# Pool-engine row gathers of the neighbour sum, with a small scratch tile and a memset after each gather

A Trainium2 kernel in raw Bass, reviewed for correctness before it was run.

## The reference

~~~python
import numpy as np
import jax
import jax.numpy as jnp
def _softmax(x, axis=-1):
    return jax.nn.softmax(x, axis=axis)
def _gelu(x):
    return jax.nn.gelu(x, approximate=True)
def _silu(x):
    return jax.nn.silu(x)
def _sigmoid(x):
    return jax.nn.sigmoid(x)
def _layernorm(x, axis=-1, eps=1e-05):
    m = jnp.mean(x, axis=axis, keepdims=True)
    v = jnp.var(x, axis=axis, keepdims=True)
    return (x - m) / jnp.sqrt(v + eps)
def _scatter_add(tgt, idx, src, axis=0):
    return tgt.at[idx].add(src)
def _segment_sum(src, seg, n):
    return jax.ops.segment_sum(src, seg, n)
kernel_name = 'mk_gps_d1_gnn_r8_133619'
def setup_inputs(seed: int=0):
    np.random.seed(seed)
    _w = jnp.asarray
    def _rec_inputs():
        import jax
        import jax.numpy as jnp
        _gk = jax.random.key(seed)
        x = -0.0002117 + 1 * jax.random.normal(jax.random.fold_in(_gk, 1), (12500, 256), jnp.float32)
        _s = jax.random.randint(jax.random.fold_in(_gk, 2), (100000,), 0, 12500, jnp.int32)
        _d = jax.random.randint(jax.random.fold_in(_gk, 3), (100000,), 0, 12500, jnp.int32)
        _loop = jnp.arange(12500, dtype=jnp.int32)
        src = jnp.concatenate([_s, _d, _loop])
        dst = jnp.concatenate([_d, _s, _loop])
        _o = jnp.argsort(dst, stable=True)
        src = src[_o]
        dst = dst[_o]
        edge_weight = jax.random.uniform(jax.random.fold_in(_gk, 12), (212500,), jnp.float32, 0.0, 0.03125)
        return (x, src, dst, edge_weight)
    x, src, dst, edge_weight = _rec_inputs()
    def _L0_gnn_setup():
        import jax, jax.numpy as jnp
        import numpy as np
        N_NODES = 12500
        N_EDGES = 400000
        DIM = 256
        LEAKY_SLOPE = 0.2
        EPS = 1e-12
        key = jax.random.key(seed)
        ks = jax.random.split(key, 8)
        embeddings = jax.random.normal(ks[0], (N_NODES, DIM), dtype=jnp.float32)
        edge_src = jax.random.randint(ks[1], (N_EDGES,), 0, N_NODES, dtype=jnp.int32)
        edge_dst = jax.random.randint(ks[2], (N_EDGES,), 0, N_NODES, dtype=jnp.int32)
        edge_val = jax.random.uniform(ks[3], (N_EDGES,), dtype=jnp.float32) / 32.0
        scale = 1.0 / np.sqrt(DIM)
        W1 = jax.random.normal(ks[4], (DIM, DIM), dtype=jnp.float32) * scale
        b1 = jax.random.normal(ks[5], (DIM,), dtype=jnp.float32) * 0.01
        W2 = jax.random.normal(ks[6], (DIM, DIM), dtype=jnp.float32) * scale
        b2 = jax.random.normal(ks[7], (DIM,), dtype=jnp.float32) * 0.01
        return {'embeddings': embeddings, 'edge_src': edge_src, 'edge_dst': edge_dst, 'edge_val': edge_val, 'W1': W1, 'b1': b1, 'W2': W2, 'b2': b2}
    _L0_gnn_all = _L0_gnn_setup()
    _L0_gnn_in = {k: v for k, v in _L0_gnn_all.items() if k in ('W1', 'b1', 'W2', 'b2')}
    del _L0_gnn_all
    def _L0_mix_setup():
        import jax, jax.numpy as jnp
        import numpy as np
        MIDC = 256
        HEADS = 8
        HEADC = MIDC // HEADS
        EPS = 1e-05
        def _ln(x, gamma, beta):
            mu = jnp.mean(x, axis=-1, keepdims=True)
            var = jnp.var(x, axis=-1, keepdims=True)
            return (x - mu) * jax.lax.rsqrt(var + EPS) * gamma + beta
        key = jax.random.key(seed)
        ks = jax.random.split(key, 8)
        B, HW, C = (8, 512, MIDC)
        s = 1.0 / np.sqrt(C)
        return {'x': jax.random.normal(ks[0], (B, HW, C), jnp.float32), 'w_qkv': jax.random.normal(ks[1], (C, 3 * C), jnp.float32) * s, 'b_qkv': jnp.zeros((3 * C,), jnp.float32), 'kln_g': jnp.ones((HEADC,), jnp.float32), 'kln_b': jnp.zeros((HEADC,), jnp.float32), 'vln_g': jnp.ones((HEADC,), jnp.float32), 'vln_b': jnp.zeros((HEADC,), jnp.float32), 'w1': jax.random.normal(ks[2], (C, C), jnp.float32) * s, 'b1': jnp.zeros((C,), jnp.float32), 'w2': jax.random.normal(ks[3], (C, C), jnp.float32) * s, 'b2': jnp.zeros((C,), jnp.float32)}
    _L0_mix_all = _L0_mix_setup()
    _L0_mix_in = {k: v for k, v in _L0_mix_all.items() if k in ('w_qkv', 'b_qkv', 'kln_g', 'kln_b', 'vln_g', 'vln_b', 'w1', 'b1', 'w2', 'b2')}
    del _L0_mix_all
    def _L0_ffn_setup():
        import math
        import jax, jax.numpy as jnp
        import numpy as np
        CAPACITY_FACTOR = 1.25
        key = jax.random.key(seed)
        ks = jax.random.split(key, 5)
        B, L, D, F, E = (8, 1024, 256, 1024, 8)
        h = jax.random.normal(ks[0], (B, L, D), dtype=jnp.float32)
        gate_w = jax.random.normal(ks[1], (D, E), dtype=jnp.float32) * 0.02
        gate_b = jnp.zeros((E,), dtype=jnp.float32)
        w1 = jax.random.normal(ks[2], (E, D, F), dtype=jnp.float32) * (1.0 / math.sqrt(D))
        b1 = jnp.zeros((E, F), dtype=jnp.float32)
        w2 = jax.random.normal(ks[3], (E, F, D), dtype=jnp.float32) * (1.0 / math.sqrt(F))
        b2 = jnp.zeros((E, D), dtype=jnp.float32)
        return {'h': h, 'gate_w': gate_w, 'gate_b': gate_b, 'w1': w1, 'b1': b1, 'w2': w2, 'b2': b2}
    _L0_ffn_all = _L0_ffn_setup()
    _L0_ffn_in = {k: v for k, v in _L0_ffn_all.items() if k in ('gate_w', 'gate_b', 'w1', 'b1', 'w2', 'b2')}
    del _L0_ffn_all
    return {'x': x, 'src': src, 'dst': dst, 'edge_weight': edge_weight, 'L0_gnn_W1': _L0_gnn_in['W1'], 'L0_gnn_b1': _L0_gnn_in['b1'], 'L0_gnn_W2': _L0_gnn_in['W2'], 'L0_gnn_b2': _L0_gnn_in['b2'], 'L0_mix_w_qkv': _L0_mix_in['w_qkv'], 'L0_mix_b_qkv': _L0_mix_in['b_qkv'], 'L0_mix_kln_g': _L0_mix_in['kln_g'], 'L0_mix_kln_b': _L0_mix_in['kln_b'], 'L0_mix_vln_g': _L0_mix_in['vln_g'], 'L0_mix_vln_b': _L0_mix_in['vln_b'], 'L0_mix_w1': _L0_mix_in['w1'], 'L0_mix_b1': _L0_mix_in['b1'], 'L0_mix_w2': _L0_mix_in['w2'], 'L0_mix_b2': _L0_mix_in['b2'], 'L0_ffn_gate_w': _L0_ffn_in['gate_w'], 'L0_ffn_gate_b': _L0_ffn_in['gate_b'], 'L0_ffn_w1': _L0_ffn_in['w1'], 'L0_ffn_b1': _L0_ffn_in['b1'], 'L0_ffn_w2': _L0_ffn_in['w2'], 'L0_ffn_b2': _L0_ffn_in['b2']}
def reference(x, src, dst, edge_weight, L0_gnn_W1, L0_gnn_b1, L0_gnn_W2, L0_gnn_b2, L0_mix_w_qkv, L0_mix_b_qkv, L0_mix_kln_g, L0_mix_kln_b, L0_mix_vln_g, L0_mix_vln_b, L0_mix_w1, L0_mix_b1, L0_mix_w2, L0_mix_b2, L0_ffn_gate_w, L0_ffn_gate_b, L0_ffn_w1, L0_ffn_b1, L0_ffn_w2, L0_ffn_b2):
    import jax
    import jax.numpy as jnp
    def _L0_gnn_ref(embeddings, edge_src, edge_dst, edge_val, W1, b1, W2, b2):
        import jax, jax.numpy as jnp
        import numpy as np
        N_NODES = 12500
        N_EDGES = 400000
        DIM = 256
        LEAKY_SLOPE = 0.2
        EPS = 1e-12
        ego_emb = embeddings @ W1.T + b1
        messages = edge_val[:, None] * embeddings[edge_src]
        neighbor_emb = jax.ops.segment_sum(messages, edge_dst, num_segments=embeddings.shape[0])
        interaction_emb = neighbor_emb * embeddings
        side_emb = (neighbor_emb + interaction_emb) @ W2.T + b2
        out = ego_emb + side_emb
        out = jnp.where(out >= 0, out, LEAKY_SLOPE * out)
        norm = jnp.sqrt(jnp.sum(out * out, axis=1, keepdims=True))
        return out / jnp.maximum(norm, EPS)
    def _L0_mix_ref(x, w_qkv, b_qkv, kln_g, kln_b, vln_g, vln_b, w1, b1, w2, b2):
        import jax, jax.numpy as jnp
        import numpy as np
        MIDC = 256
        HEADS = 8
        HEADC = MIDC // HEADS
        EPS = 1e-05
        def _ln(x, gamma, beta):
            mu = jnp.mean(x, axis=-1, keepdims=True)
            var = jnp.var(x, axis=-1, keepdims=True)
            return (x - mu) * jax.lax.rsqrt(var + EPS) * gamma + beta
        B, HW, C = x.shape
        bias = x
        qkv = (x @ w_qkv + b_qkv).reshape(B, HW, HEADS, 3 * HEADC)
        qkv = qkv.transpose(0, 2, 1, 3)
        q, k, v = jnp.split(qkv, 3, axis=-1)
        k = _ln(k, kln_g, kln_b)
        v = _ln(v, vln_g, vln_b)
        kv = jnp.einsum('bhnd,bhne->bhde', k, v) / HW
        out = jnp.einsum('bhnd,bhde->bhne', q, kv)
        out = out.transpose(0, 2, 1, 3).reshape(B, HW, C)
        ret = out + bias
        h = jax.nn.gelu(ret @ w1 + b1, approximate=False)
        return h @ w2 + b2 + bias
    def _L0_ffn_ref(h, gate_w, gate_b, w1, b1, w2, b2):
        import math
        import jax, jax.numpy as jnp
        import numpy as np
        CAPACITY_FACTOR = 1.25
        B, L, D = h.shape
        E = gate_w.shape[1]
        T = B * L
        C = max(1, math.ceil(CAPACITY_FACTOR * T / E))
        x = h.reshape(T, D)
        logits = x @ gate_w + gate_b
        probs = jax.nn.softmax(logits, axis=-1)
        idx = jnp.argmax(probs, axis=-1)
        prb = jnp.take_along_axis(probs, idx[:, None], axis=1)[:, 0]
        one_hot = jax.nn.one_hot(idx, E, dtype=jnp.float32)
        pos = (jnp.cumsum(one_hot, axis=0) * one_hot).sum(-1).astype(jnp.int32) - 1
        kept = pos < C
        pos_safe = jnp.where(kept, pos, C)
        buf = jnp.zeros((E, C, D), dtype=h.dtype).at[idx, pos_safe].set(x, mode='drop')
        hmid = jax.nn.relu(jnp.einsum('ecd,edf->ecf', buf, w1) + b1[:, None, :])
        ybuf = jnp.einsum('ecf,efd->ecd', hmid, w2) + b2[:, None, :]
        pos_g = jnp.minimum(pos, C - 1)
        y_tok = ybuf[idx, pos_g] * (prb * kept)[:, None]
        y = y_tok.reshape(B, L, D)
        y = jnp.nan_to_num(y, nan=0.0, posinf=10000.0, neginf=-10000.0)
        return y
    xn = _layernorm(x, axis=-1)
    x = x + _L0_gnn_ref(xn, src, dst, edge_weight, L0_gnn_W1, L0_gnn_b1, L0_gnn_W2, L0_gnn_b2) + _L0_mix_ref(xn[None], L0_mix_w_qkv, L0_mix_b_qkv, L0_mix_kln_g, L0_mix_kln_b, L0_mix_vln_g, L0_mix_vln_b, L0_mix_w1, L0_mix_b1, L0_mix_w2, L0_mix_b2)[0]
    x = x + _L0_ffn_ref(_layernorm(x, axis=-1)[None], L0_ffn_gate_w, L0_ffn_gate_b, L0_ffn_w1, L0_ffn_b1, L0_ffn_w2, L0_ffn_b2)[0]
    return x
_drawn_inputs = setup_inputs
def setup_inputs(seed=0):
    import zlib
    import numpy as np
    out = dict(_drawn_inputs(seed))
    spreads = {'L0_mix_b_qkv': (0.0, 0.1),
     'L0_mix_kln_g': (1.0, 0.6),
     'L0_mix_kln_b': (0.0, 0.39),
     'L0_mix_vln_g': (1.0, 0.547),
     'L0_mix_vln_b': (0.0, 0.36),
     'L0_mix_b1': (0.0, 0.1),
     'L0_mix_b2': (0.0, 0.1),
     'L0_ffn_gate_b': (0.0, 0.1),
     'L0_ffn_b1': (0.0, 0.8),
     'L0_ffn_b2': (0.0, 0.8)}
    factors = {'edge_weight': 8.0, 'L0_gnn_b1': 8.0, 'L0_gnn_W2': 8.0, 'L0_gnn_b2': 8.0}
    for name, (base, spread) in spreads.items():
        noise = np.random.default_rng([zlib.crc32(name.encode()), seed]).standard_normal(out[name].shape)
        drawn = base * np.exp(spread * noise) if base else spread * noise
        out[name] = jnp.asarray(drawn.astype(out[name].dtype))
    for name, factor in factors.items():
        out[name] = (out[name] * factor).astype(out[name].dtype)
    return out
~~~

## The kernel before

This version passed the check below.

Parts that the change does not touch are left out, as marked.

~~~python
import math
from contextlib import ExitStack
import concourse.bass as bass
from concourse import mybir
F32 = mybir.dt.float32
F32R = mybir.dt.float32r
I32 = mybir.dt.int32
ALU = mybir.AluOpType
ACT = mybir.ActivationFunctionType
AX = mybir.AxisListType
P = 128
GROUP = 4
WIN = 48
HALF = 64
MARGIN = 96
STEP = 16
WIDE = 500
EPS = 1e-5
NORM_EPS = 1e-12
LEAKY = 0.2
HEADC = 32
CAPACITY_FACTOR = 1.25
def build(nc, x, src, dst, weight, dst_grouped, gnn_w1t, gnn_b1, gnn_w2t, gnn_b2,
          wqt_bq, wkv, bkv, kv_gamma, kv_beta, mix_w1, mix_b1, mix_w2, mix_b2,
          gate_w, gate_b, ffn_w1, ffn_b1, ffn_w2, ffn_b2, out, edges):
    N, D = x.shape
    H = D // P
    T = -(-N // P)
    CHUNKS = src.shape[1]
    GROUPS = CHUNKS // GROUP
    PAIRS = GROUPS // 2
    NE = gate_w.shape[1]
    FF = ffn_w1.shape[2]
    FC = FF // P
    CAP = max(1, math.ceil(CAPACITY_FACTOR * N / NE))
    SLOT_TILES = -(-CAP // P)
    TABLE = NE * SLOT_TILES
    WIDE_WINDOWS = -(-N // WIDE)
    GE = 4
    EXPERT_W = H * FF + FC * D
    HID_W = FC * GE * P
    RT = 4
    RB = 7
    ACC_W = max(WIDE_WINDOWS * WIDE, T * P, N + WIN)
    HEADS = D // HEADC
    GP, GJ = dst_grouped.shape[0], dst_grouped.shape[1] // (GROUP * P)
    assert GP * GJ == GROUPS == 2 * PAIRS and TABLE <= P and D == 2 * P
    def rows(t):
        return min(P, N - t * P)
    ctx = ExitStack()
    before_e = ExitStack()
    with ctx:
        def sb(name, shape, dt=F32):
            return ctx.enter_context(nc.sbuf_tensor(name, shape, dt))
        def sem(name):
            return ctx.enter_context(nc.semaphore(name))
        def sems(name, n):
            return [sem(f"{name}{i}") for i in range(n)]
        xn_d = nc.dram_tensor("xn_scratch", [N, D], F32).ap()
        xnt_d = nc.dram_tensor("xnt_scratch", [H, P, T * P], F32).ap()
        h2_d = nc.dram_tensor("h2_scratch", [N, D], F32).ap()
        gmin_d = nc.dram_tensor("group_min_scratch", [GROUPS], I32).ap()
        acc = before_e.enter_context(nc.sbuf_tensor("acc", [P, H, ACC_W], F32, side="right"))
        src_sb = sb("src_sb", [P, CHUNKS], I32)
        rel_sb = sb("rel_sb", [P, CHUNKS])
        wgt_sb = sb("wgt_sb", [P, CHUNKS])
        gmin_sb = sb("gmin_sb", [P, GROUPS], I32)
        gmin_cols = sb("gmin_cols", [P, GJ], I32)
        STEPS = -(-GROUPS // STEP)
        iota_win = sb("iota_win", [P, WIN])
        iota_p = sb("iota_p", [P, P])
        ident = sb("ident", [P, P])
        upper = sb("upper", [P, P])
        ones = sb("ones", [P, P])
        eps_sb = sb("eps_sb", [P, 1])
        flag_f, flag_i = sb("flag_f", [P, 1]), sb("flag_i", [1, 1], I32)
        ROW_SLOTS = 6 * GROUP
        rows_sb = sb("rows_sb", [P, ROW_SLOTS, D])
        S_SLOTS, S_GROUPS = 3, 2
        s_sb = sb("s_sb", [P, S_SLOTS, S_GROUPS * GROUP, WIN])
        SUM_SLOTS = 2
        sums = sb("sums", [HALF + WIN, SUM_SLOTS, D])
        BA = 7
        stat6 = sb("stat6", [P, 2 * BA, 6])
        stat2 = sb("stat2", [P, 2 * BA, 2])
        std = sb("std", [P, 2 * BA])
        shift = sb("shift", [P, 2 * BA])
        wsum = sb("wsum", [P, H, 2 * HEADS])
        weff = sb("weff", [P, H, D])
        beff = sb("beff", [P, H])
        w2m_sb = sb("w2m_sb", [P, H, D])
        w1g_sb = sb("w1g_sb", [P, H, D])
        w2g_sb = sb("w2g_sb", [P, H, D])
        bias_hl = sb("bias_hl", [P, 2, D])
        bkv_hl = sb("bkv_hl", [P, 2 * D])
        ones_r = sb("ones_r", [P, P])
        b1m_sb = sb("b1m_sb", [P, H])
        ss = sb("ss", [P, 2, 2 * HEADS])
        gate_sb = sb("gate_sb", [P, H, NE])
        gateb_sb = sb("gateb_sb", [P, NE])
        far_idx = sb("far_idx", [P, 1], I32)
        far_w = sb("far_w", [P, 1])
        far_at = sb("far_at", [P, WIDE_WINDOWS])
        far_steps = sb("far_steps", [P, WIDE_WINDOWS])
        e_desc = sb("e_desc", [P, NE])
        e_base = sb("e_base", [P, NE])
        gat_i = sb("gat_i", [P, TABLE], I32)
        sca_i = sb("sca_i", [P, TABLE], I32)
        fb1 = sb("fb1", [P, NE, FC])
        ids = sb("ids", [P, T])
        nil = sb("nil", [P, 1])
        CS = 2
        c_sum = sb("c_sum", [P, CS])
        c_stat6 = sb("c_stat6", [P, 6])
        c_stat2 = sb("c_stat2", [P, CS, 2])
        c_rstd = sb("c_rstd", [P, CS])
        ARENA = 10256
        arena = before_e.enter_context(nc.sbuf_tensor("arena", [P, ARENA], F32, side="right"))
        psum = [ctx.enter_context(nc.psum_tensor(f"bank{i}", [P, 512], F32)) for i in range(8)]
        taken = [0]
        def carve(*shape):
            n = math.prod(shape)
            at = taken[0]
            taken[0] += n
            assert taken[0] <= ARENA, (taken[0], ARENA)
            v = arena[:, at:at + n]
            if len(shape) == 2:
                v = v.rearrange("p (a b) -> p a b", a=shape[0])
            elif len(shape) == 3:
                v = v.rearrange("p (a b c) -> p a b c", a=shape[0], b=shape[1])
            return v
        A_SLOTS = 4
        xa = carve(A_SLOTS, BA, D)
        taken[0] = 0
        R1 = 5
        xb = carve(R1, D)
        xnt = carve(R1, H, P)
        kvn = carve(2, 2 * D)
        sq = carve(2, 2 * D)
        wkv_sb = carve(H, 2 * D)
        bkv_sb = carve(2 * D)[0:2, :]
        bias_raw = carve(3, D)[0:2]
        bias_hi = carve(2 * D)[0:2, :]
        gam_sb = carve(2 * D)
        bet_sb = carve(2 * D)
        w1m_sb = carve(H, D)
        wqt_sb = carve(H, D + 1)
        pt_sb = carve(H, D + 1)
        starts = pt_sb[:, :, :].rearrange("p h d -> p (h d)")[:, 0:STEPS * STEP].bitcast(I32)
        kv_bd = carve(H, P)
        taken[0] = 0
        XS, RS, OS = 4, 3, 4
        c_xnt = carve(XS, H, P)
        c_rows = carve(RS, 2, D)
        c_hid = carve(2, H, P)
        c_s = carve(2, H, P)
        c_gnn = carve(2, D)
        c_base = carve(2, D)
        c_out = carve(OS, 2 * D).rearrange("p s (w d) -> p s w d", w=2)
        h2t = carve(2, H, P)
        junk = carve(D)
        lgs, lg, hot, tmp = (carve(RB, NE) for _ in range(4))
        before = carve(RB + 1, NE)
        c1, prb, lo, hi = (carve(T) for _ in range(4))
        pos_i = carve(RB).bitcast(I32)
        drop = carve(RB)
        at_row = carve(RT, P)
        at_col = carve(RT, 2 * TABLE)
        in_rows = rows_sb[:, :, :].rearrange("p a d -> p (a d)")
        iota_wide = in_rows[:, 4 * D:4 * D + WIDE]
        WIDE_SLOTS = 2
        s_wide = in_rows[:, 8 * D:8 * D + WIDE_SLOTS * WIDE].rearrange("p (a b) -> p a b", a=WIDE_SLOTS)
        idf, empty = iota_p[:, 0:TABLE], ones[:, 0:TABLE]
        sprb = upper[:, 0:TABLE]
        before_e.close()
        def sb_e(name, shape):
            return ctx.enter_context(nc.sbuf_tensor(name, shape, F32, side="right"))
        w_raw = sb_e("w_raw", [P, EXPERT_W])
        w_parts = [[sb_e(f"w{i}_{part}", [P, EXPERT_W]) for part in ("hi", "lo")] for i in range(2)]
        hid = sb_e("hid", [P, 2, HID_W])
        xg_hl = sb_e("xg_hl", [P, 2, 2 * H * GE * P])
        RELU_SLOTS = 3
        relu = sb_e("relu", [P, RELU_SLOTS, GE * P])
        YS = 3
        yo = rows_sb[:, 16:16 + 2 * YS, :].rearrange("p (a b) d -> p a b d", a=YS)
        mask_sb = rows_sb[:, 12:14, :]
        clip_sb = rows_sb[:, 14:16, :]
        b2_slots = [w[:, h, :] for w in (weff, w2m_sb) for h in range(H)][0:3]
        RX = 3 * GE
        assert RX <= 12 and ROW_SLOTS == 24
        xs_slots = [rows_sb[:, i, :] for i in range(RX)]
        ld_gmin, ld_edges, ld_gbc = sem("ld_gmin"), sem("ld_edges"), sem("ld_gbc")
        x_ld, xn_st = sems("x_ld", A_SLOTS), sems("xn_st", A_SLOTS)
        wld, wld2 = sem("weights_ld"), sem("weights_ld_late")
        row_ld = sems("row_ld", ROW_SLOTS // GROUP)
        xn_ld, xnt_st = sems("xn_ld", R1), sems("xnt_st", R1)
        c_ld, cr_ld, c_st = sems("c_ld", XS), sems("cr_ld", RS), sems("c_st", OS)
        w_ld, b1_ld = sems("w_ld", 2), sem("b1_ld")
        xs_ld, y_st = sems("xs_ld", RX), sems("y_st", YS)
        pool_seq, dve_seq, act_seq = sem("pool_seq"), sem("dve_seq"), sem("act_seq")
        consts, gmin_made, acc_zeroed = sem("consts"), sem("gmin_made"), sem("acc_zeroed")
        a_stats, a_root, a_shift = sem("a_stats"), sem("a_root"), sem("a_shift")
        a_on_act, a_on_dve = sem("a_on_act"), sem("a_on_dve")
        flag_cols, flag_row, flag_done, centred = sem("flag_cols"), sem("flag_row"), sem("flag_done"), sem("centred")
        s_built, pair_mm, pair_copied = sem("s_built"), sem("pair_mm"), sem("pair_copied")
        pair_turned, grp_added = sem("pair_turned"), sem("grp_added")
        kv_turned, kv_copied, kv_mm, kv_squared = sem("kv_turned"), sem("kv_copied"), sem("kv_mm"), sem("kv_squared")
        kv_summed, kv_rooted, kv_scaled, kv_normed = sem("kv_summed"), sem("kv_rooted"), sem("kv_scaled"), sem("kv_normed")
        kv_outer = sem("kv_outer")
        fold_kv, fold_q, fold_p, fold_w, folded = sem("fold_kv"), sem("fold_q"), sem("fold_p"), sem("fold_w"), sem("folded")
        c_h_mm, c_gelu, c_summed, c_mm, c_leaky, c_based = (
            sem("c_h_mm"), sem("c_gelu"), sem("c_summed"), sem("c_mm"), sem("c_leaky"), sem("c_based"))
        c_norm, c_stats, c_root = sem("c_norm"), sem("c_stats"), sem("c_root")
        c_squared, c_comb, c_h2, c_turned, c_copied, c_logit, c_kept = (
            sem("c_squared"), sem("c_comb"), sem("c_h2"), sem("c_turned"), sem("c_copied"), sem("c_logit"), sem("c_kept"))
        far_rows, far_s, far_sum, far_done = sem("far_rows"), sem("far_s"), sem("far_sum"), sem("far_done")
        far_dve, far_pool = sem("far_dve"), sem("far_pool")
        r_iota, r_shifted, r_exp, r_hot, r_sums, r_read = (
            sem("r_iota"), sem("r_shifted"), sem("r_exp"), sem("r_hot"), sem("r_sums"), sem("r_read"))
        t_built, t_mm, t_ready, t_scatter = sem("t_built"), sem("t_mm"), sem("t_ready"), sem("t_scatter")
        w_hi_made, w_split = sem("w_hi_made"), sem("w_split")
        tr_turned, tr_hi, tr_lo = sem("tr_turned"), sem("tr_hi"), sem("tr_lo")
        l1_mm, l1_relu, l1_rest, l2_mm = sem("l1_mm"), sem("l1_relu"), sem("l1_rest"), sem("l2_mm")
        y_biased, y_scaled, y_done = sem("y_biased"), sem("y_scaled"), sem("y_done")
        def halves(w):
            return w.rearrange("(h p) f -> p h f", p=P)
        def row(v):
            return v.rearrange("(a d) -> a d", a=1)
        def everywhere(v, n):
            return row(v).broadcast_to([P, n])
        def flat2(v):
            return v.rearrange("p a b -> p (a b)")
        def by_head(v):
            return v.rearrange("p (h c) -> p h c", c=HEADC)
        batches = [range(b, min(b + BA, T)) for b in range(0, T, BA)]
        NB = len(batches)
        ACT_TILES = 4
# ... lines 238 to 261 left out
        KV_TICKS, KV_PAIRS, C_STEPS = T + 5, 56, 9
# ... lines 263 to 298 left out
        U_E = -(-SLOT_TILES // GE)
        assert U_E >= 2
        units = [(x_, j) for x_ in range(NE) for j in range(U_E)]
        K = len(units)
# ... lines 303 to 309 left out
        def xg_of(k):
            return xg_hl[:, k % 2, :].rearrange("p (k h n) -> p k h n", k=2, h=H)
        def w1_w2(w):
            return (w[:, 0:H * FF].rearrange("p (h f) -> p h f", h=H),
                    w[:, H * FF:EXPERT_W].rearrange("p (c d) -> p c d", c=FC))
        def splits(x_):
            return 1 if x_ == 0 else U_E - 1
        def w_split_value(x_):
            return sum(splits(i) for i in range(x_ + 1))
        def pair_cuts(pair):
            return [(P, 0, len(pair))] if pair[-1] == P else [(r, i, i + 1) for i, r in enumerate(pair)]
        pairs_e = []
        for k in range(K):
            for i0 in range(0, len(sizes_of(k)), 2):
                pairs_e.append((k, i0, sizes_of(k)[i0:i0 + 2]))
        def y_st_value(q):
            return 16 * sum(len(pairs_e[i][2]) for i in range(q % YS, q + 1, YS))
        def y_cut_value(q):
            return sum(len(pair_cuts(pairs_e[i][2])) for i in range(q + 1))
        def y_tile_value(q):
            return sum(len(pairs_e[i][2]) for i in range(q + 1))
        def sync_program(sp):
            sp.dma_start(acc[0:GP, 0, 0:GJ * GROUP * P].bitcast(I32), dst_grouped).then_inc(ld_gmin, 16)
            def load_a(b):
                if b >= A_SLOTS:
                    sp.wait_ge(xn_st[b % A_SLOTS], a_dma_value(b - A_SLOTS))
                for to, frm in batch_dmas(batches[b], x, xa[:, b % A_SLOTS]):
                    sp.dma_start(to, frm).then_inc(x_ld[b % A_SLOTS], 16)
            for b in range(min(3, NB)):
                load_a(b)
            sp.dma_start(rel_sb[:, :].bitcast(I32), dst).then_inc(ld_edges, 16)
            sp.dma_start(wgt_sb[:, :], weight).then_inc(ld_edges, 16)
            sp.dma_start(src_sb[:, :], src).then_inc(ld_edges, 16)
            sp.wait_ge(gmin_made, 1)
            sp.dma_start(gmin_d.rearrange("(p j) -> p j", j=GJ), gmin_cols[0:GP, :]).then_inc(ld_gmin, 16)
            sp.wait_ge(ld_gmin, 32)
            sp.dma_start(gmin_sb[:, :], gmin_d.rearrange("(a g) -> a g", a=1).broadcast_to([P, GROUPS])
                         ).then_inc(ld_gbc, 16)
            for b in range(3, NB):
                load_a(b)
            for b in range(max(0, NB - A_SLOTS), NB):
                sp.wait_ge(xn_st[b % A_SLOTS], a_dma_value(b))
            for to, frm in ((wkv_sb[:, :, :], halves(wkv)), (bkv_sb, row(bkv).broadcast_to([2, 2 * D])),
                            (gam_sb, everywhere(kv_gamma, 2 * D)), (bet_sb, everywhere(kv_beta, 2 * D))):
                sp.dma_start(to, frm).then_inc(wld, 16)
            for to, frm in ((w1m_sb, halves(mix_w1)), (wqt_sb, halves(wqt_bq)), (w2m_sb[:, :, :], halves(mix_w2)),
                            (w1g_sb[:, :, :], halves(gnn_w1t)), (w2g_sb[:, :, :], halves(gnn_w2t)),
                            (bias_raw[:, 0, :], row(mix_b2).broadcast_to([2, D])),
                            (bias_raw[:, 1, :], row(gnn_b1).broadcast_to([2, D])),
                            (bias_raw[:, 2, :], row(gnn_b2).broadcast_to([2, D])),
                            (b1m_sb[:, :], mix_b1), (gate_sb[:, :, :], halves(gate_w)),
                            (gateb_sb[:, :], everywhere(gate_b, NE))):
                sp.dma_start(to, frm).then_inc(wld2, 16)
            def load_turned(t):
                r, o = rows(t), t % XS
                if t == 0:
                    sp.wait_ge(folded, H)
                    for k in range(max(0, T - R1), T):
                        sp.wait_ge(xnt_st[k % R1], 16 * (k // R1 + 1))
                if t >= XS:
                    sp.wait_ge(c_mm, t - XS + 1)
                sp.dma_start(c_xnt[:, o, :, 0:r], xnt_d[:, :, t * P:t * P + r].rearrange("h p n -> p h n")
                             ).then_inc(c_ld[o], 16)
            def load_rows(t):
                r, o = rows(t), t % RS
                if t >= RS:
                    sp.wait_ge(c_based, t - RS + 1)
                sp.dma_start(c_rows[0:r, o, 0, :], x[t * P:t * P + r, :]).then_inc(cr_ld[o], 16)
                sp.dma_start(c_rows[0:r, o, 1, :], xn_d[t * P:t * P + r, :]).then_inc(cr_ld[o], 16)
            for p in range(PAIRS + 1):
                for kind, k in side[p]:
                    if kind == "kv":
                        for t, s in of_tick(k, (2, 0)):
                            r = rows(t)
                            if s == 0:
                                if t >= R1:
                                    sp.wait_ge(kv_turned, t - R1 + 1)
                                sp.dma_start(xb[0:r, t % R1, :], xn_d[t * P:t * P + r, :]).then_inc(xn_ld[t % R1], 16)
                            elif s == 2:
                                sp.wait_ge(kv_copied, t + 1)
                                sp.dma_start(xnt_d[:, :, t * P:t * P + r].rearrange("h p n -> p h n"),
                                             xnt[:, t % R1, :, 0:r]).then_inc(xnt_st[t % R1], 16)
                    elif kind == "c":
                        for t, s in of_tick(k, (2, 0)):
                            if s == 0:
                                load_turned(t)
                            elif s == 2:
                                load_rows(t)
            def load_expert(x_):
                if x_ >= 1:
                    sp.wait_ge(w_split, w_split_value(x_ - 1))
                if x_ >= 3:
                    sp.wait_ge(y_biased, y_cut_value(first_pair[U_E * (x_ - 2)] - 1))
                w1, w2 = w1_w2(w_raw)
                sp.dma_start(w1, ffn_w1[x_].rearrange("(h p) f -> p h f", p=P)).then_inc(w_ld[x_ % 2], 16)
                sp.dma_start(w2, ffn_w2[x_].rearrange("(c p) d -> p c d", p=P)).then_inc(w_ld[x_ % 2], 16)
                sp.dma_start(b2_slots[x_ % 3], ffn_b2[x_:x_ + 1, :].broadcast_to([P, D])).then_inc(w_ld[x_ % 2], 16)
            sp.wait_ge(c_mm, T)
            load_expert(0)
            sp.dma_start(fb1[:, :, :], ffn_b1).then_inc(b1_ld, 16)
            for x_ in range(1, NE):
                load_expert(x_)
            for t in range(max(0, T - OS), T):
                sp.wait_ge(c_st[t % OS], 32 * (t // OS + 1))
        def gpsimd_program(pool):
            pool.memset(eps_sb[:, :], EPS).then_inc(consts, 1)
            pool.memset(stat2[:, :, :], 1.0).then_inc(consts, 1)
            pool.iota(iota_win[:, :], [[1, WIN]], base=0, channel_multiplier=0,
                      allow_small_or_imprecise_dtypes=True).then_inc(consts, 1)
            pool.iota(iota_p[:, :], [[1, P]], base=0, channel_multiplier=0,
                      allow_small_or_imprecise_dtypes=True).then_inc(consts, 1)
            pool.memset(ident[:, :], 0.0).then_inc(consts, 1)
            pool.memset(ones[:, :], 1.0).then_inc(consts, 1)
            pool.wait_ge(consts, 6)
            pool.affine_select(out=ident[:, :], in_=ident[:, :], compare_op=ALU.not_equal, fill=1.0, base=0,
                               pattern=[[-1, P]], channel_multiplier=1).then_inc(consts, 1)
            pool.affine_select(out=upper[:, :], in_=ones[:, :], compare_op=ALU.is_ge, fill=0.0, base=0,
                               pattern=[[1, P]], channel_multiplier=-1).then_inc(consts, 1)
            pool.iota(starts[:, :].rearrange("p (a b) -> p a b", b=STEP), [[per_step, STEPS], [per_group, STEP]],
                      base=-MARGIN, channel_multiplier=0).then_inc(consts, 1)
            pool.iota(e_desc[:, :], [[-1, NE]], base=NE, channel_multiplier=0,
                      allow_small_or_imprecise_dtypes=True).then_inc(r_iota, 1)
            pool.iota(e_base[:, :], [[SLOT_TILES, NE]], base=0, channel_multiplier=0,
                      allow_small_or_imprecise_dtypes=True).then_inc(r_iota, 1)
            pool.iota(ids[:, :], [[P, T]], base=1, channel_multiplier=1,
                      allow_small_or_imprecise_dtypes=True).then_inc(r_iota, 1)
            pool.wait_ge(gmin_made, 1)
            pool.memset(acc[:, :, :], 0.0).then_inc(acc_zeroed, 1)
            for b in range(max(0, NB - A_SLOTS), NB):
                pool.wait_ge(xn_st[b % A_SLOTS], a_dma_value(b))
            pool.wait_ge(ld_edges, 48)
            pool.wait_ge(flag_done, 1)
            flag = pool.value_load(flag_i[:, :], min_val=0, max_val=1)
            with pool.If(flag):
                pool.iota(iota_wide, [[1, WIDE]], base=0, channel_multiplier=0,
                          allow_small_or_imprecise_dtypes=True).then_inc(far_pool, 1)
                pool.iota(far_steps[:, :], [[-WIDE, WIDE_WINDOWS]], base=0, channel_multiplier=0,
                          allow_small_or_imprecise_dtypes=True).then_inc(far_pool, 1)
                with nc.Fori(0, CHUNKS, engines=[mybir.EngineType.Pool]) as c:
                    pool.tensor_copy(far_idx[:, :], src_sb[:, bass.ds(c, 1)]).then_inc(far_done, 1)
                    pool.wait_ge(far_done, 1)
                    pool.sem_clear(far_done)
                    pool.indirect_dma_start(out=rows_sb[:, 0, :], out_offset=None, in_=xn_d,
                                            in_offset=bass.IndirectOffsetOnAxis(ap=far_idx[:, :], axis=0)
                                            ).then_inc(far_rows, 16)
                    pool.wait_ge(far_done, 1)
                    pool.sem_clear(far_done)
            for g in range(GROUPS):
                if g >= ROW_SLOTS // GROUP:
                    pool.wait_ge(pair_mm, (g - ROW_SLOTS // GROUP) // 2 + 1)
                for c in range(g * GROUP, (g + 1) * GROUP):
                    pool.indirect_dma_start(
                        out=rows_sb[:, c % ROW_SLOTS, :], out_offset=None, in_=xn_d,
                        in_offset=bass.IndirectOffsetOnAxis(ap=src_sb[:, c:c + 1], axis=0)
                    ).then_inc(row_ld[g % len(row_ld)], 16)
            halves_done = [0]
            def split_expert(x_, k, n):
                share = slice(k * EXPERT_W // n, (k + 1) * EXPERT_W // n)
                raw, w_hi, w_lo = (w[:, share] for w in (w_raw, *w_parts[x_ % 2]))
                pool.wait_ge(w_ld[x_ % 2], 48 * (x_ // 2 + 1))
                if x_ >= 2:
                    pool.wait_ge(l2_mm, first_pair[U_E * (x_ - 1)])
                pool.tensor_copy(w_hi.bitcast(F32R), raw).then_inc(w_hi_made, 1)
                halves_done[0] += 1
                pool.wait_ge(w_hi_made, halves_done[0])
                pool.tensor_tensor(w_lo.bitcast(F32R), raw, w_hi, ALU.subtract).then_inc(w_split, 1)
            split_expert(0, 0, 1)
            def gather_unit(k):
                x_, j = units[k]
                for i, r in enumerate(sizes_of(k)):
                    n = first_tile[k] + i
                    s, col = (k * GE + i) % RX, x_ * SLOT_TILES + j * GE + i
                    if k >= RX // GE:
                        pool.wait_ge(tr_turned, first_tile[k - RX // GE + 1])
                    pool.indirect_dma_start(
                        out=xs_slots[s][0:r, :], out_offset=None, in_=h2_d,
                        in_offset=bass.IndirectOffsetOnAxis(ap=gat_i[0:r, col:col + 1], axis=0)
                    ).then_inc(xs_ld[s], 16)
            def scatter_pair(q):
                k, i0, pair = pairs_e[q]
                x_, j = units[k]
                pool.wait_ge(y_done, y_cut_value(q))
                for i, r in enumerate(pair):
                    col = x_ * SLOT_TILES + j * GE + i0 + i
                    pool.indirect_dma_start(
                        out=out, out_offset=bass.IndirectOffsetOnAxis(ap=sca_i[0:r, col:col + 1], axis=0),
                        in_=yo[0:r, q % YS, i, :], in_offset=None, bounds_check=N - 1, oob_is_err=False,
                        compute_op=ALU.add).then_inc(y_st[q % YS], 16)
            pool.wait_ge(t_ready, 1)
            for t in range(max(0, T - OS), T):
                pool.wait_ge(c_st[t % OS], 32 * (t // OS + 1))
            for k in range(min(RX // GE, K)):
                gather_unit(k)
            pool.wait_ge(t_scatter, 1)
            for k in range(-1, K):
                if k >= 0:
                    for q in range(first_pair[k], first_pair[k + 1]):
                        scatter_pair(q)
                    if k + RX // GE < K:
                        gather_unit(k + RX // GE)
                if k + 1 < K:
                    x_, j = units[k + 1]
                    if x_ + 1 < NE and j < U_E - 1:
                        split_expert(x_ + 1, j, U_E - 1)
            for q in range(max(0, len(pairs_e) - YS), len(pairs_e)):
                pool.wait_ge(y_st[q % YS], y_st_value(q))
        def tensor_program(pe):
            pe.wait_ge(consts, 8)
            pe.wait_ge(flag_cols, 1)
            pe.matmul(psum[0][0:1, 0:P], flag_f[:, :], ident[:, :], start=True, stop=True).then_inc(flag_row, 1)
            def multiply_pair(p):
                pe.wait_ge(s_built, p + 1)
                for g in (2 * p, 2 * p + 1):
                    pe.wait_ge(row_ld[g % len(row_ld)], 16 * GROUP * (g // len(row_ld) + 1))
                if p >= 2:
                    pe.wait_ge(pair_copied, p - 1)
                for j in range(GROUP):
                    for i in range(2):
                        c = (2 * p + i) * GROUP + j
                        m = pe.matmul(psum[p % 2][i * HALF:i * HALF + WIN, 0:D], s_sb[:, p % S_SLOTS, i * GROUP + j, :],
                                      rows_sb[:, c % ROW_SLOTS, :], start=j == 0, stop=j == GROUP - 1)
                m.then_inc(pair_mm, 1)
            def turn_pair(p):
                pe.wait_ge(pair_copied, p + 1)
                if p:
                    pe.wait_ge(grp_added, 2 * p)
                for h in range(H):
                    m = pe.transpose(psum[7][:, h * P:h * P + HALF + WIN], sums[:, p % SUM_SLOTS, h * P:(h + 1) * P],
                                     ident[0:HALF + WIN, 0:HALF + WIN])
                m.then_inc(pair_turned, 1)
            def kv_step(t, s):
                r, par = rows(t), t % 2
                if s == 1:
                    pe.wait_ge(xn_ld[t % R1], 16 * (t // R1 + 1))
                    if t >= 1:
                        pe.wait_ge(kv_copied, t)
                    for h in range(H):
                        m = pe.transpose(psum[4][:, h * P:h * P + r], xb[0:r, t % R1, h * P:(h + 1) * P], ident[0:r, 0:r])
                    m.then_inc(kv_turned, 1)
                elif s == 2:
                    kv = psum[2 + par]
                    pe.wait_ge(centred, 1)
                    pe.wait_ge(kv_copied, t + 1)
                    if t >= 2:
                        pe.wait_ge(kv_scaled, t - 1)
                    pe.matmul(kv[0:r, :], ones_r[:, 0:r].bitcast(F32R), bkv_hl[:, :].bitcast(F32R), start=True, stop=False)
                    for h in range(H):
                        m = pe.matmul(kv[0:r, :], xnt[:, t % R1, h, 0:r], wkv_sb[:, h, :], start=False, stop=h == H - 1)
                    m.then_inc(kv_mm, 1)
                elif s == 5:
                    pe.wait_ge(kv_normed, t + 1)
                    for h in range(H):
                        m = pe.matmul(psum[5 + h][:, 0:P], kvn[0:r, par, h * P:(h + 1) * P],
                                      kvn[0:r, par, D + h * P:D + (h + 1) * P], start=t == 0, stop=t == T - 1)
                    m.then_inc(kv_outer, 1)
            def fold_step(i):
                if i == 1:
                    pe.wait_ge(fold_kv, 1)
                    pe.wait_ge(wld2, 16 * 11)
                    for h in range(H):
                        m = pe.matmul(psum[2 + h][:, 0:D + 1], kv_bd[:, h, :], wqt_sb[:, h, :], start=True, stop=True)
                    m.then_inc(fold_q, 1)
                elif i == 2:
                    pe.wait_ge(fold_p, 1)
                    for i in range(H):
                        for h in range(H):
                            pe.matmul(psum[4 + i][:, 0:D], pt_sb[:, h, i * P:(i + 1) * P], w1m_sb[:, h, :],
                                      start=h == 0, stop=h == H - 1)
                    for i in range(H):
                        for h in range(H):
                            m = pe.matmul(psum[2 + i][:, 0:1], w1m_sb[:, h, i * P:(i + 1) * P], pt_sb[:, h, D:D + 1],
                                          start=h == 0, stop=h == H - 1)
                    m.then_inc(fold_w, 1)
            def c_step(t, s):
                r, par = rows(t), t % 2
                if s == 1:
                    pe.wait_ge(c_ld[t % XS], 16 * (t // XS + 1))
                    if t == 0:
                        pe.wait_ge(folded, H)
                    if t >= 1:
                        pe.wait_ge(c_gelu, H * t)
                    if t >= 6:
                        pe.wait_ge(c_copied, t - 5)
                    for f in range(H):
                        for h in range(H):
                            m = pe.matmul(psum[2][:, f * P:f * P + r], weff[:, h, f * P:(f + 1) * P],
                                          c_xnt[:, t % XS, h, 0:r], start=h == 0, stop=h == H - 1)
                    m.then_inc(c_h_mm, 1)
                elif s == 3:
                    mix, gnn = psum[3 + par][0:r, 0:D], psum[3 + par][0:r, D:2 * D]
                    pe.wait_ge(c_gelu, H * (t + 1))
                    pe.wait_ge(c_summed, t + 1)
                    if t >= 2:
                        pe.wait_ge(c_leaky, t - 1)
                        pe.wait_ge(c_based, t - 1)
                    pe.matmul(mix, ones_r[:, 0:r].bitcast(F32R), bias_hl[:, 0, :].bitcast(F32R), start=True, stop=False)
                    for f in range(H):
                        pe.matmul(mix, c_hid[:, par, f, 0:r], w2m_sb[:, f, :], start=False, stop=f == H - 1)
                    pe.matmul(gnn, ones_r[:, 0:r].bitcast(F32R), bias_hl[:, 1, :].bitcast(F32R), start=True, stop=False)
                    for h in range(H):
                        pe.matmul(gnn, c_xnt[:, t % XS, h, 0:r], w1g_sb[:, h, :], start=False, stop=False)
                    for h in range(H):
                        m = pe.matmul(gnn, c_s[:, par, h, 0:r], w2g_sb[:, h, :], start=False, stop=h == H - 1)
                    m.then_inc(c_mm, 1)
                elif s == 7:
                    pe.wait_ge(c_h2, t + 1)
                    if t >= 1:
                        pe.wait_ge(c_copied, t)
                    pe.wait_ge(c_gelu, H * min(t + 6, T))
                    for h in range(H):
                        m = pe.transpose(psum[2][:, D + h * P:D + h * P + r], c_out[0:r, t % OS, 0, h * P:(h + 1) * P], ident[0:r, 0:r])
# ... lines 621 to 727 left out
        def vector_program(dve):
# ... lines 729 to 1092 left out
            PIECES = 5
# ... lines 1094 to 1267 left out
def kernel(**inputs):
# ... lines 1269 to 1288 left out
    def twice(name):
        return np.concatenate([np.tile(given[f"L0_mix_kln_{name}"], heads), np.tile(given[f"L0_mix_vln_{name}"], heads)])
# ... lines 1291 to 1313 left out
    for name, a in arrays.items():
        a = np.ascontiguousarray(a)
        feeds[f"{name}_in"] = a
        args.append(nc.dram_tensor(f"{name}_in", a.shape, my.dt.from_np(a.dtype), kind="ExternalInput").ap())
    args.append(nc.dram_tensor("out_dram", (n, d), my.dt.float32, kind="ExternalOutput").ap())
# ... lines 1319 to 1322 left out
~~~

## The change

The gather loop issues one indirect DMA per edge chunk, four per group, and Pool can run ahead until the ring of row slots is full. The change puts a tiny Pool instruction behind each gather, a memset of a one-column scratch tile named `pace`, so that descriptor generation is spread out and not issued back to back. The scratch is never read, so results, semaphore counts and slot reuse stay as they were.

~~~diff
--- before.py
+++ after.py
@@ -74,8 +74,9 @@
         ones = sb("ones", [P, P])
         eps_sb = sb("eps_sb", [P, 1])
         flag_f, flag_i = sb("flag_f", [P, 1]), sb("flag_i", [1, 1], I32)
         ROW_SLOTS = 6 * GROUP
+        pace = sb("pace", [P, 1])
         rows_sb = sb("rows_sb", [P, ROW_SLOTS, D])
         S_SLOTS, S_GROUPS = 3, 2
         s_sb = sb("s_sb", [P, S_SLOTS, S_GROUPS * GROUP, WIN])
         SUM_SLOTS = 2
@@ -461,8 +462,9 @@
                     pool.indirect_dma_start(
                         out=rows_sb[:, c % ROW_SLOTS, :], out_offset=None, in_=xn_d,
                         in_offset=bass.IndirectOffsetOnAxis(ap=src_sb[:, c:c + 1], axis=0)
                     ).then_inc(row_ld[g % len(row_ld)], 16)
+                    pool.memset(pace[:, :], 0.0)
             halves_done = [0]
             def split_expert(x_, k, n):
                 share = slice(k * EXPERT_W // n, (k + 1) * EXPERT_W // n)
                 raw, w_hi, w_lo = (w[:, share] for w in (w_raw, *w_parts[x_ % 2]))
~~~

## The check

The check is the build for the chip, then a run in the instruction-level simulator with its race detector on. The run must end, and the outputs must be finite and agree with the reference within bounds. The ways it can end:

A. it passes
B. a data race: two accesses to the same memory (SBUF, PSUM or DRAM) that nothing orders, a PSUM bank conflict among them
C. a semaphore race: a wait that different increments can meet, or an increment or clear that is not ordered with a wait and can change what the wait sees
D. deadlock or hang: instructions wait on each other for ever, whether the build finds the cycle, the simulator stops, or the run times out
E. NaN or inf turns up in an output or on the way
F. wrong values: finite, but they differ from the reference by more than the check allows
G. a read of memory that was never written or still holds another tile's data, or an access out of bounds
H. the build refuses the kernel: no space, an operand or instruction that the hardware rules do not allow, or a check of the builder such as low-precision accumulation
I. the chip stops the program with an error

## The review, before the run

The change adds one `[P, 1]` tile and one Pool instruction per chunk. The doubtful points are ordering on the new tile, SBUF space, and any effect on existing counts.

**Ordering on `pace` (least trusted).** The only writer is `pool.memset(pace[:, :], 0.0)`, and no displayed line reads the tile. With 212500 edges in groups of 512, GROUPS is likely 416, so the line runs about 1664 times on the same 4 bytes per partition. It has no `.then_inc`, and nothing waits for it. The wait `pool.wait_ge(pair_mm, ...)`, which starts at g = 6, orders the matmuls and gathers but says nothing about an earlier memset's completion. Consecutive memsets are therefore a write after write on one engine, ordered only by program order.

On the chip this is harmless. The Trainium skill's page "GPSIMD Engine Reference" gives core k partitions 16k to 16k+15 of every instruction. Each core thus rewrites only bytes it wrote itself, in its own order, and the value is always 0.0. The stale case on that page is a read of partitions that another core wrote, and nothing here reads.

The open question is whether the race detector demands a semaphore for such a pair. The kernel does wait on its own engine where a result is read back: `pool.wait_ge(consts, 6)` before `affine_select` on `ident`, and `pool.wait_ge(w_hi_made, halves_done[0])` before the subtract. Both are read after write. No displayed Pool line shows an unordered write after write being accepted. The single `junk` slot beside a two-slot `c_sum` hints at one on another engine, but those lines are left out.

**Space.** Estimated bytes per partition:
- The right side holds `acc`, 2·12548·4 = 100384, and `arena`, 10256·4 = 41024, in total 141408.
- After `before_e.close()` the expert tiles take 81920 + 32768 + 16384 + 6144 = 137216, which is less.
- The left side, with CHUNKS = 1664, sums to about 70864 unpadded. `rows_sb` is 24576, the three edge tables 19968, and `gmin_sb` 1664.
- The total is about 212272 against about 212,800.
- Padding every tensor to 32 bytes would add about 432, leaving about 100.

`pace` costs 4 bytes, or 32 if padded, so it fits with little margin. A larger CHUNKS would be the danger.

**Layout.** `rows_sb` and later left-side tensors move by 4 or 32 bytes. They are 4-byte typed and stay element aligned. All views derive from their own tensors, so no index changes.

**Row slots.** `rows_sb[:, c % ROW_SLOTS, :]` has 24 slots, or six groups. Before group g ≥ 6 Pool waits for `pair_mm` ≥ (g−6)//2 + 1. For g = 6 that is pair 0, which read groups 0 and 1 and so the slots being refilled. The memset does not touch this.

**Semaphores.** Each gather still adds 16 to `row_ld[g % 6]`. PE waits for `16 * GROUP * (g // 6 + 1)`, which is 64 per visit. The memset increments nothing, so no wait can be met early or left short.

**Deadlock.** The memset has no wait and Pool is in order. It delays gathers but cannot block them, and PE and DVE do not wait on it.

**The far path.** The `Fori` loop inside `pool.If(flag)` lies before the changed loop and is unchanged. `pace` does not alias `iota_wide`, `s_wide`, or the `yo`, `mask_sb` and `clip_sb` views in `rows_sb`.

**Engine rules.** A Pool memset of fp32 in SBUF over 128 partitions is a form this kernel already uses for `eps_sb`. It touches no PSUM.

**Numerics and uninitialised reads.** `pace` is write-only in the displayed code and the gathered rows are identical, so no value changes.

Every suspicion but the first is closed by a line or a count. The first is harmless on the chip and rests on the detector treating one engine's writes to the same bytes as ordered.

Chances: A 0.60, B 0.31, C 0.01, D 0.01, E 0.01, F 0.01, G 0.01, H 0.03, I 0.01.

Forecast: A

## The result

The version failed with a data race.

~~~text
RaceCondition: Single-core race (core 0)
WRITE(pace) without proper synchronization with prior op WRITE(pace) which is Pool instruction #20, but this WRITE is only synchronized with Pool instructions through #14.
Prior Instruction I-1084 :  PL Memset out=[dt.float32@pace_set:[[1, 128], [1, 1]]] mode=Const constant=0 
Current Instruction I-1088 :  PL Memset out=[dt.float32@pace_set:[[1, 128], [1, 1]]] mode=Const constant=0 
~~~

## The repair

A later version passed the same check. Against the failing version:

~~~diff
--- before.py
+++ after.py
@@ -69,19 +69,18 @@
         STEPS = -(-GROUPS // STEP)
         iota_win = sb("iota_win", [P, WIN])
         iota_p = sb("iota_p", [P, P])
         ident = sb("ident", [P, P])
         upper = sb("upper", [P, P])
         ones = sb("ones", [P, P])
         eps_sb = sb("eps_sb", [P, 1])
         flag_f, flag_i = sb("flag_f", [P, 1]), sb("flag_i", [1, 1], I32)
         ROW_SLOTS = 6 * GROUP
-        pace = sb("pace", [P, 1])
         rows_sb = sb("rows_sb", [P, ROW_SLOTS, D])
         S_SLOTS, S_GROUPS = 3, 2
         s_sb = sb("s_sb", [P, S_SLOTS, S_GROUPS * GROUP, WIN])
         SUM_SLOTS = 2
         sums = sb("sums", [HALF + WIN, SUM_SLOTS, D])
         BA = 7
         stat6 = sb("stat6", [P, 2 * BA, 6])
         stat2 = sb("stat2", [P, 2 * BA, 2])
         std = sb("std", [P, 2 * BA])
@@ -457,19 +456,20 @@
                     pool.sem_clear(far_done)
             for g in range(GROUPS):
                 if g >= ROW_SLOTS // GROUP:
                     pool.wait_ge(pair_mm, (g - ROW_SLOTS // GROUP) // 2 + 1)
                 for c in range(g * GROUP, (g + 1) * GROUP):
                     pool.indirect_dma_start(
                         out=rows_sb[:, c % ROW_SLOTS, :], out_offset=None, in_=xn_d,
                         in_offset=bass.IndirectOffsetOnAxis(ap=src_sb[:, c:c + 1], axis=0)
                     ).then_inc(row_ld[g % len(row_ld)], 16)
-                    pool.memset(pace[:, :], 0.0)
+                    pool.memset(flag_f[:, :], 0.0).then_inc(pool_seq, 1)
+                    pool.wait_ge(pool_seq, c + 1)
             halves_done = [0]
             def split_expert(x_, k, n):
                 share = slice(k * EXPERT_W // n, (k + 1) * EXPERT_W // n)
                 raw, w_hi, w_lo = (w[:, share] for w in (w_raw, *w_parts[x_ % 2]))
                 pool.wait_ge(w_ld[x_ % 2], 48 * (x_ // 2 + 1))
                 if x_ >= 2:
                     pool.wait_ge(l2_mm, first_pair[U_E * (x_ - 1)])
                 pool.tensor_copy(w_hi.bitcast(F32R), raw).then_inc(w_hi_made, 1)
                 halves_done[0] += 1
~~~

## Which parts matter

Each of these was run through the same check:

- only the part of the repair at lines 466 to 466 (from `pool.memset(pace[:, :], 0.0)`) of the failing version: passed the check

## Why

**The fault.** The change puts `pool.memset(pace[:, :], 0.0)` at the end of every trip of the chunk loop. Every trip writes the same bytes, the whole of `pace`. The memset carries no `.then_inc`, so no semaphore records its completion directly, and no wait in this loop covers it.

The waits that Pool meets in this loop do not help. `pool.wait_ge(pair_mm, ...)` starts at `g >= ROW_SLOTS // GROUP`. It tells Pool that a pair's matmuls are done and that the row slots they read are free. Those matmuls waited for the gathers through `row_ld`, and nothing in that chain depends on a memset having completed.

**How the message arises.** Both accesses in the report are `WRITE(pace)`, and both are printed as `PL Memset` on `pace_set`. The earlier one is Pool instruction #20. When the later one runs, Pool is known to have finished its own instructions only "through #14". Since #20 lies past #14, the detector has no proof that the first write is complete before the second. Program order on Pool did not count as proof. Which trips the two memsets belong to, and which earlier wait supplies #14, are not counted out here.

**What the repair does.** It replaces the memset with two lines:

- `pool.memset(flag_f[:, :], 0.0).then_inc(pool_seq, 1)`
- `pool.wait_ge(pool_seq, c + 1)`

`c` runs from 0 upward without gaps over all groups. No other use of `pool_seq` is printed. If the memsets alone increment it, trip `c` brings it to exactly `c + 1`. Pool cannot leave the trip until that memset is complete, so the next write starts after the previous one has ended. This is a real ordering and does not merely hide the pair from the detector. It also makes Pool stop for each memset.

**Which lines matter.** The run with only the part at line 466 passed. In that run `pace` is still declared and simply unused. Removing `pace = sb("pace", [P, 1])` is therefore cleanup, and the extra tile caused no failure.

**What the evidence does not settle.** The passing part changes two things at once: the target (`flag_f` for `pace`) and the increment with its wait. No run separates them. By the message, the increment and wait are the working piece, because moving bare memsets to `flag_f` would leave the same unordered write pair there (not run). Keeping `pace` and adding only `.then_inc(pool_seq, 1)` and the wait should pass as well (not run). Dropping the memset and its tile restores the version before the change, which passed.

Reusing `flag_f` also needs its earlier readers to be finished. PE reads it in the matmul that increments `flag_row`, and Pool waits for `flag_done` before the loop. The lines that join those two are left out, but the passing runs raise no objection.

## On a chip

Probably only the checker objects: every memset writes the same constant, and no printed line reads `pace`. The Trainium skill's "GPSIMD Engine Reference" says each Pool core serves its own 16 partitions of every instruction, and the stale case it measures is a read of another core's partitions. It does not treat repeated writes, and no chip run is shown, so this is an inference.

## The review in hindsight

The review found the exact pair, ranked it as the least trusted place and gave B 0.31, but chose A. The step that went wrong is its close: "The first is harmless on the chip and rests on the detector treating one engine's writes to the same bytes as ordered." Harmlessness on the chip does not answer a check defined as two accesses that nothing orders, and the ordering by program order was assumed.

The review had already written that "No displayed Pool line shows an unordered write after write being accepted." It then cited `junk` and `c_sum` as a hint, noting itself that their use is in lines left out, so that hint carried no weight.

The printed Pool code pointed the other way. `ident` is rewritten only after `pool.wait_ge(consts, 6)`. `far_idx` is rewritten inside a loop that waits on `far_done`. Gather slots are refilled behind `pair_mm`, and later expert weights behind `l2_mm`. A semaphore named `pool_seq` is declared beside `dve_seq` and `act_seq`, which suggests that engines are ordered against themselves. The new memset was the only displayed repeated Pool write with neither an increment nor a wait.

The counts for space, slots and `row_ld` were not contradicted by the runs.

## What to carry to other kernels

When a change adds a Pool, VectorE or ScalarE instruction that writes a fixed scratch tile inside an unrolled loop, treat each trip's write as a hazard against the previous trip's write, even on one engine and even if nothing reads the tile. An instruction with no increment gives a later wait no signal of its own to use, so its completion has to be shown in some other way. For each buffer that Pool, VectorE or ScalarE rewrites, find the wait or the explicit drain that proves the previous write complete; here an increment on the memset with a wait for `c + 1` was in the version that passed.
